# A change to a kernel

A Trainium2 kernel in raw Bass. Each change is traced through the code before it is run; then its result is given, and at the end why.

## The inputs

From the reference program:

~~~python
kernel_name = 'mk_decoder_postln_d1_seqx_r8_b02db5'
~~~

The reference program's inputs, by name, type and shape:

~~~text
x: float32 [64, 128, 128]
ctx_1024: float32 [64, 120, 128]
L0_attn_Wq: float32 [128, 128]
L0_attn_bq: float32 [128]
L0_attn_Wk: float32 [128, 128]
L0_attn_bk: float32 [128]
L0_attn_Wv: float32 [128, 128]
L0_attn_bv: float32 [128]
L0_attn_Wo: float32 [128, 128]
L0_attn_bo: float32 [128]
L0_attn_slopes: float32 [16]
L0_ffn_Wg: float32 [128, 8]
L0_ffn_W1: float32 [8, 128, 256]
L0_ffn_W2: float32 [8, 256, 128]
~~~

## The kernel

This version passes the check below. Parts that the changes do not touch are left out, as marked.

~~~python
from contextlib import ExitStack
import numpy as np
import concourse.bass as bass
from concourse import mybir
ACT = mybir.ActivationFunctionType
ALU = mybir.AluOpType
AX = mybir.AxisListType
# ... lines 8 to 13 stand in the diff
H, HD = 16, 8
NG, NC_ = 4, 4
E, F = 8, 256
T = B * S
CAP = max(1, T // E)
NT = T // P + E
# ... lines 20 to 32 stand in the diff
    with st:
        def sb(name, shape, dt=F32):
            return st.enter_context(nc.sbuf_tensor(name, shape, dt))
        def bank(name):
            return st.enter_context(nc.psum_tensor(name, [P, 512], F32))
        def sem(name):
            return st.enter_context(nc.semaphore(name))
# ... lines 40 to 54 stand in the diff
        x_sb = [sb(f"x_sb{u}", [P, P]) for u in range(2)]
# ... lines 56 to 68 stand in the diff
        mv1, mv2 = sb("mv1", [P, 2]), sb("mv2", [P, 2])
# ... lines 70 to 76 stand in the diff
        tok_a, tok_b, tok_c, prob = (sb(n, [P, B, E]) for n in ("tok_a", "tok_b", "tok_c", "prob"))
        ro_t, ro_u, weight = sb("ro_t", [P, B]), sb("ro_u", [P, B]), sb("weight", [P, B])
# ... lines 79 to 81 left out
        need, before = sb("need", [P, 1]), sb("before", [P, 1])
# ... lines 83 to 88 left out
        RS = 4
        row_stage = [sb(f"row_stage{i}", [P, ROW]) for i in range(RS)]
        pos_stage = [sb(f"pos_stage{i}", [P, 1], I32) for i in range(RS)]
        xs = [sb(f"xs{i}", [P, ROW]) for i in range(RS)]
        xs_t = [sb(f"xs_t{i}", [P, P]) for i in range(2)]
        hid = [sb(f"hid{i}", [P, F]) for i in range(2)]
        hid_t = sb("hid_t", [P, 2, P])
        y1 = sb("y1", [P, P])
        y2 = [sb(f"y2_{i}", [P, P]) for i in range(RS)]
# ... lines 98 to 106 stand in the diff
        dve_step gate_max_ready gate_exp gates_turned counted sel_turned ranked found searched bit_ready
        table_ready staged0 staged1 staged2 staged3 scattered0 scattered1 scattered2 scattered3 xs_in0 xs_in1 xs_in2 xs_in3
        xs_turned xs_t_ready hid_made hid_ready hid_turned hid_t_ready y_made y1_ready st3_ready mv3_ready ve3_ready
# ... lines 110 to 118 stand in the diff
         dve_step, gate_max_ready, gate_exp, gates_turned, counted, sel_turned, ranked, found, searched, bit_ready,
# ... lines 120 to 130 left out
        def ge(eng, semaphore, value):
            if not (isinstance(value, int) and value <= 0):
                eng.wait_ge(semaphore, value)
# ... lines 134 to 144 stand in the diff
                step(j, j % RS, lambda d: (j + d) // RS, j == 0, False)
            n = (NT - 1 - lead) // RS
            with eng.Fori(0, n) as i:
# ... lines 148 to 153 left out
        def _(sp):
            def front(n, u):
                sp.dma_start(xt_sb[u][:, :], xt[n]).then_inc(front_in[u], 16)
            def back(n, u):
                sp.dma_start(x_sb[u][:, :], x[n]).then_inc(back_in[u], 16)
# ... lines 159 to 184 stand in the diff
                sp.dma_start(xs[u][:, :], sorted_rows[bass.ts(j, P), :]).then_inc(xs_in[u], 16)
            for j in range(RS):
                load_rows(j, j)
            with sp.Fori(0, NT // RS - 1) as i:
                for u in range(RS):
                    j = i * RS + u
                    sp.wait_ge(y1_ready, j + 1)
                    sp.wait_ge(tok_ready, j + 1)
# ... lines 193 to 215 stand in the diff
                    pe.wait_ge(q_ready, b + 1)
                ge(pe, probs_ready, 4 * b + g - 3)
                r = slice(32 * g, 32 * g + 32)
                for c in range(NC_):
# ... lines 220 to 232 stand in the diff
                r = slice(32 * g, 32 * g + 32)
                for c in range(NC_):
# ... lines 235 to 255 stand in the diff
            def score2(p, u, loads):
                pe.wait_ge(back_in[u], loads * 48)
                pe.wait_ge(x1t_ready, p + 1)
                pe.matmul(slot[2][:, 0:SK], x1t[:, :], ct_sb[u][:, :], start=True, stop=True).then_inc(scored2, 1)
            def turn_p2(p):
                pe.wait_ge(p2_ready, p + 1)
                pe.transpose(slot[3][0:SK, :], p2[:, :], ident).then_inc(p2_turned, 1)
            def attend2(p, u):
                pe.wait_ge(p2t_ready, p + 1)
                pe.wait_ge(t1_ready, p + 1)
                pe.matmul(slot[0], p2t[:, :], c_sb[u][:, :], start=True, stop=True).then_inc(attended2, 1)
            def turn_x2(p):
                pe.wait_ge(x2_ready, p + 1)
                pe.transpose(slot[1], x2[:, :], ident).then_inc(x2_turned, 1)
            def gate(p):
                pe.wait_ge(x2t_ready, p + 1)
                pe.wait_ge(p2_ready, p + 1)
# ... lines 273 to 328 stand in the diff
            mm.then_inc(gates_turned, 1)
            def count(n, rhs, weights, dst):
                pe.wait_ge(searched, n)
                pe.matmul(dst, weights, rhs, start=True, stop=True).then_inc(counted, 1)
# ... lines 333 to 338 left out
            for b4 in range(4):
                mm = pe.transpose(score_bank[0][:, b4 * P:(b4 + 1) * P], ex_a[:, b4 * P:(b4 + 1) * P], ident)
            mm.then_inc(sel_turned, 1)
# ... lines 342 to 348 stand in the diff
                pe.transpose(score_bank[0][:, 0:P], xs[u4][:, 0:D], ident).then_inc(xs_turned, 1)
            def hidden(j, u2):
                e = pe.value_load(tile_ei[0:1, bass.ds(j, 1)], min_val=0, max_val=E - 1)
                pe.wait_ge(xs_t_ready, j + 1)
# ... lines 353 to 360 stand in the diff
                pe.matmul(y_bank[u2][:, 0:D], hid_t[:, 0, :], w2_sb[:, e, 0, :], start=True, stop=False)
                pe.matmul(y_bank[u2][:, 0:D], hid_t[:, 1, :], w2_sb[:, e, 1, :], start=False, stop=True).then_inc(y_made, 1)
            pe.wait_ge(table_ready, 1)
            turn_rows(0, 0, 1)
            def ffn(j, u4, turn, first, last):
                u2 = u4 % 2
# ... lines 367 to 377 left out
        def _(dve):
            steps = [0]
            def then(ins):
# ... lines 381 to 425 stand in the diff
                dve.tensor_tensor(t1[:, :], slot[0], x_plus_bias[u][:, :], ALU.add).then_inc(t1_ready, 1)
                dve.wait_ge(t1_ready, p + 1)
                dve.bn_stats(stats1[:, :], t1[:, :]).then_inc(st1_ready, 1)
                alone(dve)
                dve.wait_ge(st1_ready, p + 1)
                dve.bn_aggr(mv1[:, :], stats1[:, :]).then_inc(mv1_ready, 1)
            def norm1(p):
                dve.wait_ge(rstd1_ready, p + 1)
                dve.tensor_scalar(x1[:, :], t1[:, :], mv1[:, 0:1], rstd1[:, 0:1], ALU.subtract,
                                  ALU.mult).then_inc(x1_ready, 1)
            def row_max2(p):
                dve.wait_ge(scored2, p + 1)
                dve.tensor_reduce(neg_max2[:, :], slot[2][:, 0:SK], AX.X, ALU.max, negate=True).then_inc(max2_ready, 1)
            def residual2(p):
# ... lines 440 to 449 left out
                dve.bn_aggr(mv2[:, :], stats2[:, :]).then_inc(mv2_ready, 1)
            def norm2(p):
                dve.wait_ge(rstd2_ready, p + 1)
                dve.tensor_scalar(x2[:, :], t2[:, :], mv2[:, 0:1], rstd2[:, 0:1], ALU.subtract,
                                  ALU.mult).then_inc(x2_ready, 1)
# ... lines 455 to 493 stand in the diff
            then(dve.tensor_reduce(ro_t[:, :], logits[:, :, :], AX.X, ALU.max))
            dve.tensor_tensor(tok_a[:, :, :], logits[:, :, :], over_e(ro_t[:, :]), ALU.subtract).then_inc(gate_max_ready, 1)
# ... lines 496 to 505 left out
            base = steps[0]
# ... lines 507 to 585 left out
            def stage(t, r):
                dve.tensor_copy(row_stage[r][:, :], rows[:, t, :]).then_inc(staged[r], 1)
# ... lines 588 to 590 left out
            with dve.Fori(1, B // RS) as i:
                for r in range(RS):
                    dve.wait_ge(scattered[r], i * 16)
# ... lines 594 to 603 stand in the diff
                dve.wait_ge(y1_ready, j + 1)
                dve.bn_stats(stats3[:, :], y1[:, :]).then_inc(st3_ready, 1)
# ... lines 606 to 609 left out
                dve.tensor_scalar(y2[u4][:, :], y1[:, :], mv3[:, 0:1], rstd3[:, 0:1], ALU.subtract,
                                  ALU.mult).then_inc(y2_ready, 1)
# ... lines 612 to 616 left out
            hidden_rows(NT - 1)
# ... lines 618 to 634 stand in the diff
            def exp2(p):
                act.wait_ge(max2_ready, p + 1)
                nc.scalar.activation(p2[:, :], slot[2][:, 0:SK], ACT.Exp, bias=neg_max2[:, 0:1],
                                     accum_out=sum2[:, :]).then_inc(p2_ready, 1)
            def keep_p2t(p):
                act.wait_ge(p2_turned, p + 1)
                nc.scalar.activation(p2t[:, :], slot[3][0:SK, :], ACT.Copy).then_inc(p2t_ready, 1)
            def exp(b, g):
                act.wait_ge(rescored, 4 * b + g + 1)
                nc.scalar.activation(probs_t[:, g, :], score_bank[g][:, :], ACT.Exp).then_inc(probs_ready, 1)
# ... lines 645 to 671 stand in the diff
                act.wait_ge(xs_turned, j + 1)
                nc.scalar.activation(xs_t[u2][:, :], score_bank[0][:, 0:P], ACT.Copy).then_inc(xs_t_ready, 1)
            def gelu(j, u2):
                act.wait_ge(hid_made, j + 1)
                nc.scalar.activation(hid[u2][:, :], score_bank[2 + u2][:, 0:F], ACT.Gelu).then_inc(hid_ready, 1)
            keep_rows_t(0, 0)
            def ffn(j, u4, turn, first, last):
                u2 = u4 % 2
# ... lines 680 to 684 left out
        def _(pool):
# ... lines 686 to 692 left out
            def rstd(mv, ve, r, have, mid, done, n):
                pool.wait_ge(have, n)
                pool.tensor_tensor(ve[:, :], mv[:, 1:2], eps[:, :], ALU.add).then_inc(mid, 1)
                pool.wait_ge(mid, n)
                pool.tensor_tensor(r[:, :], ve[:, :], neg_half[:, :], ALU.pow).then_inc(done, 1)
            def add_bias(b, u, loads):
                pool.wait_ge(back_in[u], loads * 48)
                pool.tensor_tensor(x_plus_bias[u][:, :], x_sb[u][:, :], out_bias[:, :], ALU.add).then_inc(xb_ready, 1)
            def keep_row(p):
                alone(pool)
                pool.wait_ge(x2_ready, p + 1)
# ... lines 704 to 722 stand in the diff
                for r in range(RS):
# ... lines 724 to 743 left out
def constants():
    c = np.zeros((P, C_N), np.float32)
# ... lines 746 to 754 stand in the diff
    c[:, C_TRI:C_TRI + P] = p[:, None] < p[None, :]
    c[:, C_DESC:C_DESC + E] = E - np.arange(E)
    c[:, C_TILE:C_TILE + NT] = np.arange(NT)
# ... lines 758 to 783 stand in the diff
    nc = bacc.Bacc("TRN2", target_bir_lowering=False, num_devices=1)
    arrays = {f"in_{k}": np.ascontiguousarray(v) for k, v in arrays.items()}
# ... lines 786 to 790 left out
~~~

## The check

Each version is built for the chip and then run in the instruction-level simulator with its race detector on. The run must end, and the outputs must be finite and agree with the reference within bounds. A version can fail by a data race, a semaphore race, a deadlock, NaN or inf, wrong values, a read of memory that it has not written, or a refusal by the build. The simulator fills memory that was never written with NaN and refuses most reads of bytes that still belong to an earlier tile.

## Change 1, to the kernel above

~~~diff
--- before.py
+++ after.py
@@ -8,6 +8,7 @@
 F32 = mybir.dt.float32
 BF16 = mybir.dt.bfloat16
 I32 = mybir.dt.int32
+F32R = mybir.dt.float32r
 P = 128
 B, S, D = 64, 128, 128
 SK = 120
@@ -20,13 +21,16 @@
 ROW = D + 2
 EPS = 1e-5
 PROB_BITS = 30
-SLOPE_ROW, POS_ROW, MAX_ROW = HD, HD + 1, HD + 2
-C_ID, C_TQ, C_TK, C_SAME, C_BELOW, C_TRI = (i * P for i in range(6))
-C_DESC = 6 * P
+SLOPE_ROW, POS_ROW, MAX_ROW = 3 * HD, 3 * HD + 2, 3 * HD + 4
+VW = 5 * HD
+C_ID, C_TQ, C_KAUG, C_SAME, C_BELOW, C_TRI = (i * P for i in range(6))
+C_QH, C_QL, C_KH, C_KL = (6 * P + i * NC_ * P for i in range(4))
+C_V, C_D = (6 * P + 4 * NC_ * P + i * 2 * P for i in range(2))
+C_DESC = C_D + 2 * P
 C_TILE = C_DESC + E
 C_ONES = C_TILE + NT
-C_KONE = C_ONES + P
-C_TOK = C_KONE + 1
+C_LOW = C_ONES + P
+C_TOK = C_LOW + 1
 C_N = C_TOK + T // P
 def attention_ffn(nc, x, xt, ctx_in, ctxt, wq, wk, wv, wo, bq, bk, slopes, bv, bo, wg, w1, w2, consts, out):
     st = ExitStack()
@@ -40,15 +44,17 @@
         sorted_rows = nc.dram_tensor("sorted_rows", [NT * P, ROW], F32, kind="Internal").ap()
         cst = sb("cst", [P, C_N])
         ident = cst[:, C_ID:C_ID + P]
-        wq_sb, wk_sb, wo_sb = (sb(n, [P, NC_, P]) for n in ("wq_sb", "wk_sb", "wo_sb"))
-        wv_sb, wg_sb = sb("wv_sb", [P, P]), sb("wg_sb", [P, E])
+        wq_sb, wk_sb, wv_sb, wo_sb = (sb(n, [P, P]) for n in ("wq_sb", "wk_sb", "wv_sb", "wo_sb"))
+        wg_sb = sb("wg_sb", [P, E])
         w1_sb, w2_sb = sb("w1_sb", [P, E, F]), sb("w2_sb", [P, E, 2, D])
-        bq_sb, bk_sb, sl_sb = (sb(n, [P, NC_]) for n in ("bq_sb", "bk_sb", "sl_sb"))
+        bq_sb, bk_sb, sl_sb = sb("bq_sb", [P, 1]), sb("bk_sb", [P, 1]), sb("sl_sb", [P, NC_])
         bv_sb, bo_sb = sb("bv_sb", [P, 1]), sb("bo_sb", [1, P])
-        q_add, k_add = sb("q_add", [P, NC_, P]), sb("k_add", [P, NC_, P])
+        ident_r = sb("ident_r", [P, P], F32R)
+        spread = {n: sb(f"spread_{n}", [P, NC_, P], F32R) for n in ("qh", "ql", "kh", "kl")}
+        q_rows_added, k_rows_added = sb("q_rows_added", [P, NC_, P], F32R), sb("k_rows_added", [P, NC_, P], F32R)
+        aug, aug_h = sb("aug", [P, NC_, P]), sb("aug_h", [P, NC_, P], F32R)
         bv_wide, out_bias = sb("bv_wide", [P, P]), sb("out_bias", [P, P])
         tri_bf, ones_bf = sb("tri_bf", [P, P], BF16), sb("ones_bf", [P, P], BF16)
-        ones32 = cst[:, C_ONES:C_ONES + 32]
         neg_half, eps = sb("neg_half", [P, 1]), sb("eps", [P, 1])
         blank_row = sb("blank_row", [P, ROW])
         xt_sb = [sb(f"xt_sb{u}", [P, P]) for u in range(2)]
@@ -56,13 +62,16 @@
         c_sb = [sb(f"c_sb{u}", [SK, P]) for u in range(2)]
         ct_sb = [sb(f"ct_sb{u}", [P, SK]) for u in range(2)]
         x_plus_bias = [sb(f"x_plus_bias{u}", [P, P]) for u in range(2)]
-        qt = [sb(f"qt{u}", [P, NC_, P]) for u in range(2)]
-        kt = [sb(f"kt{u}", [P, NC_, P]) for u in range(2)]
-        v_sb = [sb(f"v_sb{u}", [P, P]) for u in range(2)]
-        q_less_max = sb("q_less_max", [P, NC_, P])
-        neg_max = sb("neg_max", [P, NC_, P])
+        q_hi, q_lo, k_hi, k_lo = (sb(n, [P, P], F32R) for n in ("q_hi", "q_lo", "k_hi", "k_lo"))
+        qt = [sb(f"qt{u}", [P, NC_, P], F32R) for u in range(2)]
+        kt = [sb(f"kt{u}", [P, NC_, P], F32R) for u in range(2)]
+        v_sb = [sb(f"v_sb{u}", [P, H, VW]) for u in range(2)]
+        q_less_max = sb("q_less_max", [P, NC_, P], F32R)
+        neg_max = sb("neg_max", [P, NG, NC_])
+        max_rows = sb("max_rows", [P, NC_, P], F32R)
         probs_t = sb("probs_t", [P, NG, 512])
-        den_rec, heads_out = sb("den_rec", [P, 512]), sb("heads_out", [P, NC_, P])
+        sums = sb("sums", [P, 2, P])
+        den_rec, heads_out = sb("den_rec", [P, P]), sb("heads_out", [P, P])
         t1, x1, t2, x2 = (sb(n, [P, P]) for n in ("t1", "x1", "t2", "x2"))
         x1t, x2t, p2, p2t = sb("x1t", [P, P]), sb("x2t", [P, P]), sb("p2", [P, SK]), sb("p2t", [SK, P])
         stats1, stats2 = sb("stats1", [P, 6]), sb("stats2", [P, 6])
@@ -70,7 +79,8 @@
         ve1, ve2, rstd1, rstd2 = (sb(n, [P, 1]) for n in ("ve1", "ve2", "rstd1", "rstd2"))
         neg_max2, sum2, rec2 = (sb(n, [P, 1]) for n in ("neg_max2", "sum2", "rec2"))
         rows = sb("rows", [P, B, ROW])
-        proj_bank, pv_bank, den_bank, tail_bank = (bank(n) for n in ("proj_bank", "pv_bank", "den_bank", "tail_bank"))
+        proj_bank, query_bank, value_bank, tail_bank = (
+            bank(n) for n in ("proj_bank", "query_bank", "value_bank", "tail_bank"))
         score_bank = [bank(f"score_bank{g}") for g in range(NG)]
         slot = [tail_bank[:, i * P:(i + 1) * P] for i in range(4)]
         logits = sb("logits", [P, B, E])
@@ -98,9 +108,9 @@
         tok_i = [sb(f"tok_i{i}", [P, 1], I32) for i in range(RS)]
         stats3, mv3, ve3, rstd3 = sb("stats3", [P, 6]), sb("mv3", [P, 2]), sb("ve3", [P, 1]), sb("rstd3", [P, 1])
         names = """weights_in prep blank_made front_in0 front_in1 back_in0 back_in1 blanks_out
-        k_proj q_proj v_proj scored max_turned rescored pv_done projected x1_turned scored2 p2_turned
+        qkv_made k_spread q_spread scored max_added rescored summed compacted projected x1_turned scored2 p2_turned
         attended2 x2_turned gated bias_made
-        k_ready q_ready max_ready qm_ready den_ready heads_ready t1_ready st1_ready mv1_ready x1_ready
+        hi_ready lo_ready k_ready q_ready max_ready max_hi_ready max_lo_ready qm_ready sums_ready den_ready heads_ready t1_ready st1_ready mv1_ready x1_ready
         max2_ready rec2_ready t2_ready st2_ready mv2_ready x2_ready logits_ready
         x1t_ready p2_ready v_ready p2t_ready probs_ready x2t_ready
         xb_ready ve1_ready rstd1_ready ve2_ready rstd2_ready row_kept
@@ -110,9 +120,10 @@
         rstd3_ready y2_ready tok_ready out_stored0 out_stored1 out_stored2 out_stored3""".split()
         s = {n: sem(n) for n in names}
         (weights_in, prep, blank_made, front_in0, front_in1, back_in0, back_in1, blanks_out,
-         k_proj, q_proj, v_proj, scored, max_turned, rescored, pv_done, projected, x1_turned, scored2, p2_turned,
+         qkv_made, k_spread, q_spread, scored, max_added, rescored, summed, compacted, projected, x1_turned, scored2,
+         p2_turned,
          attended2, x2_turned, gated, bias_made,
-         k_ready, q_ready, max_ready, qm_ready, den_ready, heads_ready, t1_ready, st1_ready, mv1_ready, x1_ready,
+         hi_ready, lo_ready, k_ready, q_ready, max_ready, max_hi_ready, max_lo_ready, qm_ready, sums_ready, den_ready, heads_ready, t1_ready, st1_ready, mv1_ready, x1_ready,
          max2_ready, rec2_ready, t2_ready, st2_ready, mv2_ready, x2_ready, logits_ready,
          x1t_ready, p2_ready, v_ready, p2t_ready, probs_ready, x2t_ready,
          xb_ready, ve1_ready, rstd1_ready, ve2_ready, rstd2_ready, row_kept,
@@ -134,11 +145,15 @@
         def alone(eng):
             eng.wait_ge(weights_in, N_WEIGHTS)
         def batches(eng, step):
-            step(0, 0, lambda d: d // 2, True, False)
-            with eng.Fori(0, (B - 2) // 2) as i:
+            def peeled(b):
+                step(b, b % 2, lambda d: (b + d) // 2, (b + 1 < B, b < B, 1 <= b <= B, b >= 2))
+            for b in range(3):
+                peeled(b)
+            with eng.Fori(0, (B - 4) // 2) as i:
                 for u in range(2):
-                    step(i * 2 + (1 + u), (1 + u) % 2, lambda d: i + (1 + u + d) // 2, False, False)
-            step(B - 1, (B - 1) % 2, lambda d: (B - 1 + d) // 2, False, True)
+                    step(i * 2 + (3 + u), (3 + u) % 2, lambda d: i + (3 + u + d) // 2, (True,) * 4)
+            for b in range(B - 1, B + 2):
+                peeled(b)
         def tiles(eng, step):
             lead = RS + 1
             for j in range(lead):
@@ -159,26 +174,25 @@
                 sp.dma_start(c_sb[u][:, :], ctx_in[n]).then_inc(back_in[u], 16)
                 sp.dma_start(ct_sb[u][:, :], ctxt[n]).then_inc(back_in[u], 16)
             front(0, 0)
+            back(0, 0)
             front(1, 1)
-            back(0, 0)
             back(1, 1)
-            sp.wait_ge(q_proj, 1)
+            sp.wait_ge(qkv_made, 1)
             front(2, 0)
+            sp.wait_ge(qkv_made, 2)
+            front(3, 1)
+            def turn(b, u):
+                sp.wait_ge(attended2, b - 1)
+                sp.wait_ge(xb_ready, b - 1)
+                back(b, u)
+                if not isinstance(b, int) or b + 2 < B:
+                    sp.wait_ge(qkv_made, b + 1)
+                    front(b + 2, u)
             with sp.Fori(0, (B - 4) // 2) as i:
                 for v in range(2):
-                    b, u = i * 2 + (1 + v), (1 + v) % 2
-                    sp.wait_ge(q_proj, b + 1)
-                    front(b + 2, u)
-                    sp.wait_ge(attended2, b)
-                    sp.wait_ge(xb_ready, b)
-                    back(b + 1, 1 - u)
-            for b in (B - 3, B - 2):
-                if b + 2 < B:
-                    sp.wait_ge(q_proj, b + 1)
-                    front(b + 2, b % 2)
-                sp.wait_ge(attended2, b)
-                sp.wait_ge(xb_ready, b)
-                back(b + 1, (b + 1) % 2)
+                    turn(i * 2 + (2 + v), v)
+            turn(B - 2, 0)
+            turn(B - 1, 1)
             for r in range(RS):
                 sp.wait_ge(scattered[r], 16 * (B // RS))
             def load_rows(j, u):
@@ -193,23 +207,28 @@
                     load_rows(j + RS, u)
         @block.tensor
         def _(pe):
-            def project_k(n, u, loads):
+            def project(n, u, loads):
                 pe.wait_ge(front_in[u], loads * 16)
-                ge(pe, q_ready, n)
+                ge(pe, k_ready, n)
+                pe.matmul(proj_bank[:, 0:P], wk_sb[:, :], xt_sb[u][:, :], start=True, stop=True)
+                pe.matmul(proj_bank[:, P:2 * P], wq_sb[:, :], xt_sb[u][:, :], start=True, stop=True)
+                pe.matmul(proj_bank[:, 2 * P:3 * P], xt_sb[u][:, :], wv_sb[:, :], start=True,
+                          stop=True).then_inc(qkv_made, 1)
+            def spread_rows(dst, added, hi, lo, to_hi, to_lo):
                 for c in range(NC_):
-                    mm = pe.matmul(proj_bank[:, c * P:(c + 1) * P], wk_sb[:, c, :], xt_sb[u][:, :], start=True, stop=True)
-                mm.then_inc(k_proj, 1)
-            def project_v(n, u):
-                ge(pe, v_ready, n)
-                pe.matmul(den_bank[:, 0:P], xt_sb[u][:, :], wv_sb[:, :], start=True, stop=True).then_inc(v_proj, 1)
-            def project_q(n, u):
-                if isinstance(n, int) and n == 0:
-                    pe.wait_ge(k_ready, 1)
-                else:
-                    pe.wait_ge(qm_ready, n)
-                for c in range(NC_):
-                    mm = pe.matmul(proj_bank[:, c * P:(c + 1) * P], wq_sb[:, c, :], xt_sb[u][:, :], start=True, stop=True)
-                mm.then_inc(q_proj, 1)
+                    pe.matmul(dst[:, c * P:(c + 1) * P], to_hi[:, c, :], hi[:, :], start=(c == 0), stop=False,
+                              skip_group_check=True)
+                    pe.matmul(dst[:, c * P:(c + 1) * P], to_lo[:, c, :], lo[:, :], start=False, stop=False,
+                              skip_group_check=True)
+                return pe.matmul(dst[:, :], ident_r[:, :], added[:, :, :], start=False, stop=True,
+                                 skip_group_check=True)
+            def spread_keys(n):
+                pe.wait_ge(lo_ready, n + 1)
+                spread_rows(proj_bank, k_rows_added, k_hi, k_lo, spread["kh"], spread["kl"]).then_inc(k_spread, 1)
+            def spread_queries(n):
+                pe.wait_ge(lo_ready, n + 1)
+                ge(pe, qm_ready, n)
+                spread_rows(query_bank, q_rows_added, q_hi, q_lo, spread["qh"], spread["ql"]).then_inc(q_spread, 1)
             def score(b, u, g):
                 if g == 0:
                     pe.wait_ge(k_ready, b + 1)
@@ -220,13 +239,12 @@
                     mm = pe.matmul(score_bank[g][:, c * P:(c + 1) * P], qt[u][r, c, :], kt[u][r, c, :],
                                    start=True, stop=True, tile_position=(32 * g, 0))
                 mm.then_inc(scored, 1)
-            def turn_max(b, last):
-                pe.wait_ge(max_ready, 4 * b + 4)
-                if not last:
-                    pe.wait_ge(k_ready, b + 2)
+            def add_max(b):
+                pe.wait_ge(max_lo_ready, b + 1)
                 for c in range(NC_):
-                    mm = pe.transpose(proj_bank[:, c * P:(c + 1) * P], neg_max[:, c, :], ident)
-                mm.then_inc(max_turned, 1)
+                    mm = pe.matmul(query_bank[:, c * P:(c + 1) * P], max_rows[:, c, :], ident_r[:, :], start=False,
+                                   stop=True, skip_group_check=True)
+                mm.then_inc(max_added, 1)
             def rescore(b, u, g):
                 if g == 0:
                     pe.wait_ge(qm_ready, b + 1)
@@ -235,21 +253,28 @@
                     mm = pe.matmul(score_bank[g][:, c * P:(c + 1) * P], kt[u][r, c, :], q_less_max[r, c, :],
                                    start=True, stop=True, tile_position=(32 * g, 0))
                 mm.then_inc(rescored, 1)
-            def values(b, u, g, values_kept=0):
-                if g == 0:
-                    ge(pe, heads_ready, b)
-                    pe.wait_ge(v_ready, values_kept)
-                pe.wait_ge(probs_ready, 4 * b + g + 1)
-                r = slice(32 * g, 32 * g + 32)
-                pe.matmul(pv_bank[r, :], v_sb[u][:, r], probs_t[:, g, :], start=True, stop=True,
-                          tile_position=(0, 32 * g))
-                pe.matmul(den_bank[r, :], ones32, probs_t[:, g, :], start=True, stop=True,
-                          tile_position=(0, 32 * g)).then_inc(pv_done, 1)
+            def sum_values(p, u):
+                pe.wait_ge(probs_ready, 4 * p + 4)
+                for c in range(NC_):
+                    w = slice(HD, VW) if c % 2 == 0 else slice(0, VW - HD)
+                    q = slice((c // 2) * P, (c // 2 + 1) * P)
+                    for g in range(NG):
+                        r = slice(32 * g, 32 * g + 32)
+                        mm = pe.matmul(value_bank[r, q], v_sb[u][:, NC_ * g + c, w],
+                                       probs_t[:, g, c * P:(c + 1) * P], start=(c % 2 == 0), stop=(c % 2 == 1),
+                                       tile_position=(0, 32 * g))
+                mm.then_inc(summed, 1)
+            def compact(p):
+                pe.wait_ge(sums_ready, p + 1)
+                for i, base in enumerate((C_V, C_D)):
+                    for t in range(2):
+                        mm = pe.matmul(value_bank[:, (2 + i) * P:(3 + i) * P], cst[:, base + t * P:base + (t + 1) * P],
+                                       sums[:, t, :], start=(t == 0), stop=(t == 1))
+                mm.then_inc(compacted, 1)
             def project_out(p):
                 pe.wait_ge(heads_ready, p + 1)
-                for c in range(NC_):
-                    mm = pe.matmul(slot[0], heads_out[:, c, :], wo_sb[:, c, :], start=(c == 0), stop=(c == NC_ - 1))
-                mm.then_inc(projected, 1)
+                ge(pe, logits_ready, p)
+                pe.matmul(slot[0], heads_out[:, :], wo_sb[:, :], start=True, stop=True).then_inc(projected, 1)
             def turn_x1(p):
                 pe.wait_ge(x1_ready, p + 1)
                 pe.transpose(slot[1], x1[:, :], ident).then_inc(x1_turned, 1)
@@ -273,56 +298,49 @@
                 pe.matmul(slot[2][:, 0:E], x2t[:, :], wg_sb[:, :], start=True, stop=True).then_inc(gated, 1)
             pe.wait_ge(weights_in, N_WEIGHTS)
             pe.wait_ge(prep, 1)
-            for c in range(NC_):
-                pe.matmul(slot[0], bv_wide[:, :], wo_sb[:, c, :], start=(c == 0), stop=False)
+            pe.matmul(slot[0], bv_wide[:, :], wo_sb[:, :], start=True, stop=False)
             pe.matmul(slot[0], cst[0:1, C_ONES:C_ONES + P], bo_sb[:, :], start=False, stop=True).then_inc(bias_made, 1)
             pe.wait_ge(prep, 2)
-            project_k(0, 0, 1)
-            project_v(0, 0)
-            project_q(0, 0)
-            def step(b, u, half, first, last):
-                p, n = b - 1, b + 1
-                score(b, u, 0)
-                if not first:
-                    project_out(p)
-                score(b, u, 1)
-                if not last:
-                    project_k(n, 1 - u, half(1) + 1)
-                    project_v(n, 1 - u)
-                score(b, u, 2)
-                if not first:
-                    turn_x1(p)
-                score(b, u, 3)
-                if not first:
-                    score2(p, 1 - u, half(-1) + 1)
-                turn_max(b, last)
-                if not first:
-                    turn_p2(p)
-                rescore(b, u, 0)
-                if not first:
-                    attend2(p, 1 - u)
-                rescore(b, u, 1)
-                values(b, u, 0, b + 1 if last else b + 2)
-                if not last:
-                    project_q(n, 1 - u)
-                if not first:
-                    turn_x2(p)
-                rescore(b, u, 2)
-                values(b, u, 1)
-                if not first:
-                    gate(p)
-                rescore(b, u, 3)
-                values(b, u, 2)
-                values(b, u, 3)
+            project(0, 0, 1)
+            spread_keys(0)
+            spread_queries(0)
+            def step(b, u, half, stages):
+                proj, sco, val, tail = stages
+                n, p, t, w = b + 1, b - 1, b - 2, 1 - u
+                if tail:
+                    project_out(t)
+                if sco:
+                    for g in range(NG):
+                        score(b, u, g)
+                if val:
+                    sum_values(p, w)
+                if tail:
+                    turn_x1(t)
+                    score2(t, u, half(-2) + 1)
+                if proj:
+                    project(n, w, half(1) + 1)
+                if sco:
+                    add_max(b)
+                if val:
+                    compact(p)
+                if tail:
+                    turn_p2(t)
+                if proj:
+                    spread_keys(n)
+                if sco:
+                    rescore(b, u, 0)
+                    rescore(b, u, 1)
+                if tail:
+                    attend2(t, u)
+                if sco:
+                    rescore(b, u, 2)
+                    rescore(b, u, 3)
+                if proj:
+                    spread_queries(n)
+                if tail:
+                    turn_x2(t)
+                    gate(t)
             batches(pe, step)
-            p, u = B - 1, (B - 1) % 2
-            project_out(p)
-            turn_x1(p)
-            score2(p, u, B // 2)
-            turn_p2(p)
-            attend2(p, u)
-            turn_x2(p)
-            gate(p)
             pe.wait_ge(found, 1)
             for b4 in range(4):
                 mm = pe.transpose(score_bank[0][:, b4 * P:(b4 + 1) * P], ex_b[:, b4 * P:(b4 + 1) * P], ident)
@@ -342,7 +360,7 @@
             pe.wait_ge(found, 3)
             pe.matmul(score_bank[1][:, :], tri_bf[:, :], onehot_bf[:, :, :], start=True, stop=True)
             pe.matmul(score_bank[2][:, :], ones_bf[:, :], onehot_bf[:, :, :], start=True, stop=True).then_inc(ranked, 1)
-            y_bank = [den_bank, proj_bank]
+            y_bank = [tail_bank, proj_bank]
             h_bank = [score_bank[2], score_bank[3]]
             def turn_rows(j, u4, loads):
                 pe.wait_ge(xs_in[u4], loads * 16)
@@ -353,8 +371,8 @@
                 pe.matmul(h_bank[u2][:, 0:F], xs_t[u2][:, :], w1_sb[:, e, :], start=True, stop=True).then_inc(hid_made, 1)
             def turn_hidden(j, u2):
                 pe.wait_ge(hid_ready, j + 1)
-                pe.transpose(pv_bank[:, 0:P], hid[u2][:, 0:P], ident)
-                pe.transpose(pv_bank[:, P:2 * P], hid[u2][:, P:2 * P], ident).then_inc(hid_turned, 1)
+                pe.transpose(value_bank[:, 0:P], hid[u2][:, 0:P], ident)
+                pe.transpose(value_bank[:, P:2 * P], hid[u2][:, P:2 * P], ident).then_inc(hid_turned, 1)
             def back_to_rows(j, u2):
                 e = pe.value_load(tile_ei[0:1, bass.ds(j, 1)], min_val=0, max_val=E - 1)
                 pe.wait_ge(hid_t_ready, j + 1)
@@ -381,45 +399,52 @@
                 steps[0] += 1
                 ins.then_inc(dve_step, 1)
                 dve.wait_ge(dve_step, steps[0])
-            then(dve.memset(neg_max[:, :, :], 0.0))
+            for u in range(2):
+                then(dve.memset(v_sb[u][:, :, :], 0.0))
+                then(dve.memset(v_sb[u][:, :, 3 * HD:4 * HD], 1.0))
+            then(dve.memset(max_rows[:, :, :].bitcast(F32), 0.0))
             dve.wait_ge(weights_in, N_WEIGHTS)
             then(dve.memset(bv_wide[:, :], 0.0))
             dve.tensor_scalar(bv_wide[:, :], bv_wide[:, :], bv_sb[:, 0:1], None, ALU.add).then_inc(prep, 1)
             then(dve.tensor_scalar(bq_sb[:, :], bq_sb[:, :], HD ** -0.5, None, ALU.mult))
-            then(dve.tensor_tensor(bq_sb[:, :], bq_sb[:, :], sl_sb[:, :], ALU.add))
-            then(dve.tensor_scalar(bk_sb[:, :], bk_sb[:, :], cst[:, C_KONE:C_KONE + 1], None, ALU.add))
+            then(dve.tensor_copy(ident_r[:, :], ident))
+            for name, at in (("qh", C_QH), ("ql", C_QL), ("kh", C_KH), ("kl", C_KL)):
+                then(dve.tensor_copy(spread[name][:, :, :],
+                                     cst[:, at:at + NC_ * P].rearrange("p (c r) -> p c r", c=NC_)))
             for c in range(NC_):
-                then(dve.tensor_scalar(q_add[:, c, :], cst[:, C_TQ:C_TQ + P], bq_sb[:, c:c + 1], None, ALU.mult))
-                then(dve.tensor_scalar(k_add[:, c, :], cst[:, C_TK:C_TK + P], bk_sb[:, c:c + 1], None, ALU.mult))
+                then(dve.tensor_copy(k_rows_added[:, c, :], cst[:, C_KAUG:C_KAUG + P]))
+                then(dve.tensor_scalar(aug[:, c, :], cst[:, C_TQ:C_TQ + P], sl_sb[:, c:c + 1], None, ALU.mult))
+            then(dve.tensor_scalar(aug_h[:, :, :], aug[:, :, :], cst[:, C_LOW:C_LOW + 1], None, ALU.mult))
+            then(dve.tensor_tensor(q_rows_added[:, :, :], aug[:, :, :], aug_h[:, :, :].bitcast(F32), ALU.subtract))
             then(dve.tensor_copy(tri_bf[:, :], cst[:, C_TRI:C_TRI + P]))
             then(dve.memset(ones_bf[:, :], 1.0))
-            dve.tensor_scalar(wq_sb[:, :, :], wq_sb[:, :, :], HD ** -0.5, None, ALU.mult).then_inc(prep, 1)
+            dve.tensor_scalar(wq_sb[:, :], wq_sb[:, :], HD ** -0.5, None, ALU.mult).then_inc(prep, 1)
             dve.wait_ge(bias_made, 1)
             dve.tensor_copy(out_bias[:, :], slot[0]).then_inc(prep, 1)
-            def k_rows(n, u):
-                dve.wait_ge(k_proj, n + 1)
-                dve.tensor_tensor(kt[u][:, :, :], proj_bank[:, :].rearrange("p (c t) -> p c t", c=NC_), k_add[:, :, :],
-                                  ALU.add).then_inc(k_ready, 1)
-            def q_rows(n, u):
-                dve.wait_ge(q_proj, n + 1)
-                dve.tensor_tensor(qt[u][:, :, :], proj_bank[:, :].rearrange("p (c t) -> p c t", c=NC_), q_add[:, :, :],
-                                  ALU.add).then_inc(q_ready, 1)
+            def low_parts(n):
+                dve.wait_ge(hi_ready, n + 1)
+                dve.scalar_tensor_tensor(k_lo[:, :], proj_bank[:, 0:P], bk_sb[:, 0:1], k_hi[:, :].bitcast(F32),
+                                         ALU.add, ALU.subtract)
+                dve.scalar_tensor_tensor(q_lo[:, :], proj_bank[:, P:2 * P], bq_sb[:, 0:1], q_hi[:, :].bitcast(F32),
+                                         ALU.add, ALU.subtract).then_inc(lo_ready, 1)
             def row_max(b, g):
                 dve.wait_ge(scored, 4 * b + g + 1)
-                if g == 0:
-                    ge(dve, max_turned, b)
-                dve.tensor_reduce(neg_max[:, :, 32 * g + MAX_ROW], score_bank[g][:, :].rearrange("p (c k) -> p c k", c=NC_),
+                dve.tensor_reduce(neg_max[:, g, :], score_bank[g][:, :].rearrange("p (c k) -> p c k", c=NC_),
                                   AX.X, ALU.max, negate=True).then_inc(max_ready, 1)
-            def q_with_max(b, u):
-                dve.wait_ge(max_turned, b + 1)
-                dve.tensor_tensor(q_less_max[:, :, :], proj_bank[:, :].rearrange("p (c t) -> p c t", c=NC_),
-                                  qt[u][:, :, :], ALU.add).then_inc(qm_ready, 1)
-            def normalise(b):
-                dve.wait_ge(pv_done, 4 * b + 4)
-                dve.reciprocal(den_rec[:, :], den_bank[:, :]).then_inc(den_ready, 1)
-                dve.wait_ge(den_ready, b + 1)
-                dve.tensor_tensor(heads_out[:, :, :], pv_bank[:, :].rearrange("p (c t) -> p c t", c=NC_),
-                                  den_rec[:, :].rearrange("p (c t) -> p c t", c=NC_), ALU.mult).then_inc(heads_ready, 1)
+            max_view = max_rows[:, :, :].rearrange("p c (g r) -> p g c r", g=NG)
+            def split_max(b):
+                dve.wait_ge(max_ready, 4 * b + 4)
+                ge(dve, max_added, b)
+                dve.tensor_copy(max_view[:, :, :, MAX_ROW], neg_max[:, :, :]).then_inc(max_hi_ready, 1)
+                dve.wait_ge(max_hi_ready, b + 1)
+                dve.tensor_tensor(max_view[:, :, :, MAX_ROW + 1], neg_max[:, :, :],
+                                  max_view[:, :, :, MAX_ROW].bitcast(F32), ALU.subtract).then_inc(max_lo_ready, 1)
+            def normalise(p):
+                dve.wait_ge(compacted, p + 1)
+                dve.reciprocal(den_rec[:, :], value_bank[:, 3 * P:4 * P]).then_inc(den_ready, 1)
+                dve.wait_ge(den_ready, p + 1)
+                dve.tensor_tensor(heads_out[:, :], value_bank[:, 2 * P:3 * P], den_rec[:, :],
+                                  ALU.mult).then_inc(heads_ready, 1)
             def residual1(p, u):
                 dve.wait_ge(projected, p + 1)
                 dve.wait_ge(xb_ready, p + 1)
@@ -455,39 +480,32 @@
             def keep_logits(p):
                 dve.wait_ge(gated, p + 1)
                 dve.tensor_copy(logits[:, p, :], slot[2][:, 0:E]).then_inc(logits_ready, 1)
-            k_rows(0, 0)
-            q_rows(0, 0)
-            def step(b, u, half, first, last):
-                p, n = b - 1, b + 1
-                row_max(b, 0)
-                if not first:
-                    residual1(p, 1 - u)
-                row_max(b, 1)
-                if not last:
-                    k_rows(n, 1 - u)
-                row_max(b, 2)
-                if not first:
-                    norm1(p)
-                row_max(b, 3)
-                if not first:
-                    row_max2(p)
-                q_with_max(b, u)
-                if not first:
-                    residual2(p)
-                if not last:
-                    q_rows(n, 1 - u)
-                if not first:
-                    norm2(p)
-                    keep_logits(p)
-                normalise(b)
+            low_parts(0)
+            def step(b, u, half, stages):
+                proj, sco, val, tail = stages
+                n, p, t = b + 1, b - 1, b - 2
+                if tail:
+                    residual1(t, u)
+                if sco:
+                    row_max(b, 0)
+                    row_max(b, 1)
+                if tail:
+                    norm1(t)
+                if sco:
+                    row_max(b, 2)
+                    row_max(b, 3)
+                    split_max(b)
+                if tail:
+                    row_max2(t)
+                if proj:
+                    low_parts(n)
+                if val:
+                    normalise(p)
+                if tail:
+                    residual2(t)
+                    norm2(t)
+                    keep_logits(t)
             batches(dve, step)
-            p, u = B - 1, (B - 1) % 2
-            residual1(p, u)
-            norm1(p)
-            row_max2(p)
-            residual2(p)
-            norm2(p)
-            keep_logits(p)
             def over_e(a):
                 return a.unsqueeze(2).broadcast_to([P, B, E])
             dve.wait_ge(logits_ready, B)
@@ -594,10 +612,10 @@
                     stage(i * RS + r, r)
             def hidden_rows(j):
                 dve.wait_ge(hid_turned, j + 1)
-                dve.tensor_copy(hid_t[:, :, :], pv_bank[:, 0:F].rearrange("p (c t) -> p c t", c=2)).then_inc(hid_t_ready, 1)
+                dve.tensor_copy(hid_t[:, :, :], value_bank[:, 0:F].rearrange("p (c t) -> p c t", c=2)).then_inc(hid_t_ready, 1)
             def ffn_norm(j, u4, stores):
                 dve.wait_ge(y_made, j + 1)
-                dve.scalar_tensor_tensor(y1[:, :], [den_bank, proj_bank][u4 % 2][:, 0:D], xs[u4][:, D:D + 1], xs[u4][:, 0:D], ALU.mult,
+                dve.scalar_tensor_tensor(y1[:, :], [tail_bank, proj_bank][u4 % 2][:, 0:D], xs[u4][:, D:D + 1], xs[u4][:, 0:D], ALU.mult,
                                          ALU.add).then_inc(y1_ready, 1)
                 ge(dve, out_stored[u4], stores * 16)
                 dve.tensor_copy(tok_i[u4][:, :], xs[u4][:, D + 1:D + 2]).then_inc(tok_ready, 1)
@@ -618,17 +636,37 @@
             ffn_norm(NT - 1, (NT - 1) % RS, (NT - 1) // RS)
         @block.scalar
         def _(act):
-            for dst, src in ((cst[:, :], consts), (wq_sb[:, :, :], wq), (wk_sb[:, :, :], wk), (wv_sb[:, :], wv),
-                             (wo_sb[:, :, :], wo), (bq_sb[:, :], bq), (bk_sb[:, :], bk), (sl_sb[:, :], slopes),
+            for dst, src in ((cst[:, :], consts), (wq_sb[:, :], wq), (wk_sb[:, :], wk), (wv_sb[:, :], wv),
+                             (wo_sb[:, :], wo), (bq_sb[:, :], bq), (bk_sb[:, :], bk), (sl_sb[:, :], slopes),
                              (bv_sb[:, :], bv), (bo_sb[:, :], bo), (wg_sb[:, :], wg),
                              (w1_sb[:, 0:4, :], w1[0:4].rearrange("e d f -> d e f")),
                              (w1_sb[:, 4:8, :], w1[4:8].rearrange("e d f -> d e f")),
                              (w2_sb[:, :, 0, :], w2[:, 0:P, :].rearrange("e f d -> f e d")),
                              (w2_sb[:, :, 1, :], w2[:, P:F, :].rearrange("e f d -> f e d"))):
                 act.dma_start(dst, src).then_inc(weights_in, 16)
-            def keep_v(n, u):
-                act.wait_ge(v_proj, n + 1)
-                nc.scalar.activation(v_sb[u][:, :], den_bank[:, 0:P], ACT.Copy).then_inc(v_ready, 1)
+            def high_parts(n, u):
+                act.wait_ge(qkv_made, n + 1)
+                nc.scalar.activation(k_hi[:, :], proj_bank[:, 0:P], ACT.Identity, bias=bk_sb[:, 0:1])
+                nc.scalar.activation(q_hi[:, :], proj_bank[:, P:2 * P], ACT.Identity, bias=bq_sb[:, 0:1])
+                nc.scalar.activation(v_sb[u][:, :, HD:2 * HD],
+                                     proj_bank[:, 2 * P:3 * P].rearrange("p (h d) -> p h d", h=H),
+                                     ACT.Copy).then_inc(hi_ready, 1)
+            def keep_keys(n, u):
+                act.wait_ge(k_spread, n + 1)
+                nc.scalar.activation(kt[u][:, :, :], proj_bank[:, :].rearrange("p (c t) -> p c t", c=NC_),
+                                     ACT.Copy).then_inc(k_ready, 1)
+            def keep_queries(n, u):
+                act.wait_ge(q_spread, n + 1)
+                nc.scalar.activation(qt[u][:, :, :], query_bank[:, :].rearrange("p (c t) -> p c t", c=NC_),
+                                     ACT.Copy).then_inc(q_ready, 1)
+            def keep_less_max(b):
+                act.wait_ge(max_added, b + 1)
+                nc.scalar.activation(q_less_max[:, :, :], query_bank[:, :].rearrange("p (c t) -> p c t", c=NC_),
+                                     ACT.Copy).then_inc(qm_ready, 1)
+            def keep_sums(p):
+                act.wait_ge(summed, p + 1)
+                nc.scalar.activation(sums[:, :, :], value_bank[:, 0:2 * P].rearrange("p (t q) -> p t q", t=2),
+                                     ACT.Copy).then_inc(sums_ready, 1)
             def keep_x1t(p):
                 act.wait_ge(x1_turned, p + 1)
                 nc.scalar.activation(x1t[:, :], slot[1], ACT.Copy, scale=D ** -0.5).then_inc(x1t_ready, 1)
@@ -645,27 +683,35 @@
             def keep_x2t(p):
                 act.wait_ge(x2_turned, p + 1)
                 nc.scalar.activation(x2t[:, :], slot[1], ACT.Copy).then_inc(x2t_ready, 1)
-            keep_v(0, 0)
-            def step(b, u, half, first, last):
-                p, n = b - 1, b + 1
-                if not last:
-                    keep_v(n, 1 - u)
-                if not first:
-                    keep_x1t(p)
-                    exp2(p)
-                    keep_p2t(p)
-                exp(b, 0)
-                exp(b, 1)
-                if not first:
-                    keep_x2t(p)
-                exp(b, 2)
-                exp(b, 3)
+            act.wait_ge(prep, 2)
+            high_parts(0, 0)
+            keep_keys(0, 0)
+            keep_queries(0, 0)
+            def step(b, u, half, stages):
+                proj, sco, val, tail = stages
+                n, p, t, w = b + 1, b - 1, b - 2, 1 - u
+                if tail:
+                    keep_x1t(t)
+                if val:
+                    keep_sums(p)
+                if tail:
+                    exp2(t)
+                if proj:
+                    high_parts(n, w)
+                if sco:
+                    keep_less_max(b)
+                if tail:
+                    keep_p2t(t)
+                if proj:
+                    keep_keys(n, w)
+                if sco:
+                    for g in range(NG):
+                        exp(b, g)
+                if proj:
+                    keep_queries(n, w)
+                if tail:
+                    keep_x2t(t)
             batches(act, step)
-            p = B - 1
-            keep_x1t(p)
-            exp2(p)
-            keep_p2t(p)
-            keep_x2t(p)
             act.wait_ge(gate_max_ready, 1)
             nc.scalar.activation(tok_b[:, :, :], tok_a[:, :, :], ACT.Exp).then_inc(gate_exp, 1)
             def keep_rows_t(j, u2):
@@ -704,19 +750,17 @@
                 pool.tensor_copy(rows[:, p, 0:D], x2[:, :]).then_inc(row_kept, 1)
             pool.wait_ge(weights_in, N_WEIGHTS)
             pool.wait_ge(prep, 3)
-            def step(b, u, half, first, last):
-                p = b - 1
-                if not first:
-                    rstd(mv1, ve1, rstd1, mv1_ready, ve1_ready, rstd1_ready, p + 1)
-                add_bias(b, u, half(0) + 1)
-                if not first:
-                    rstd(mv2, ve2, rstd2, mv2_ready, ve2_ready, rstd2_ready, p + 1)
-                    keep_row(p)
+            def step(b, u, half, stages):
+                proj, sco, val, tail = stages
+                p, t = b - 1, b - 2
+                if tail:
+                    rstd(mv1, ve1, rstd1, mv1_ready, ve1_ready, rstd1_ready, t + 1)
+                if val:
+                    add_bias(p, 1 - u, half(-1) + 1)
+                if tail:
+                    rstd(mv2, ve2, rstd2, mv2_ready, ve2_ready, rstd2_ready, t + 1)
+                    keep_row(t)
             batches(pool, step)
-            p = B - 1
-            rstd(mv1, ve1, rstd1, mv1_ready, ve1_ready, rstd1_ready, p + 1)
-            rstd(mv2, ve2, rstd2, mv2_ready, ve2_ready, rstd2_ready, p + 1)
-            keep_row(p)
             pool.wait_ge(blanks_out, 16 * NT)
             last_slot = pool.to_reg(NT * P - 1)
             with pool.Fori(2, 2 * (B // RS) + 2, 2) as both:
@@ -746,9 +790,19 @@
     p = np.arange(P)
     row = p % 32
     c[:, C_ID:C_ID + P] = np.eye(P)
-    c[:, C_TQ:C_TQ + P] = np.where((row == POS_ROW)[:, None], -p[None, :], 1)
-    c[:, C_TK:C_TK + P] = np.where((row == SLOPE_ROW)[:, None], p[None, :], 1)
-    c[:, C_KONE] = (row == SLOPE_ROW) | (row == POS_ROW) | (row == MAX_ROW)
+    c[:, C_TQ:C_TQ + P] = np.where(((row == POS_ROW) | (row == POS_ROW + 1))[:, None], -p[None, :], 1)
+    c[:, C_KAUG:C_KAUG + P] = np.where(((row == SLOPE_ROW) | (row == SLOPE_ROW + 1))[:, None], p[None, :],
+                                       ((row >= POS_ROW) & (row < MAX_ROW + 2))[:, None])
+    c[:, C_LOW] = (row == SLOPE_ROW + 1) | (row == POS_ROW + 1)
+    g, r = p // 32, p % HD
+    third = row // HD
+    for base, thirds in ((C_QH, (0, 1)), (C_QL, (2,)), (C_KH, (0, 2)), (C_KL, (1,))):
+        for t in range(NC_):
+            c[32 * g + HD * t + r, base + P * t + p] = np.isin(third, thirds)
+    for base, up in ((C_V, 0), (C_D, 2 * HD)):
+        for t in range(2):
+            mine = row // (2 * HD) == t
+            c[(32 * g + up + row % (2 * HD))[mine], base + P * t + p[mine]] = 1
     same = p[:, None] % E == p[None, :] % E
     c[:, C_SAME:C_SAME + P] = same
     c[:, C_BELOW:C_BELOW + P] = same & (p[:, None] < p[None, :])
@@ -758,26 +812,17 @@
     c[:, C_ONES:C_ONES + P] = 1
     c[:, C_TOK:C_TOK + T // P] = p[:, None] + P * np.arange(T // P)[None, :]
     return c
-def by_group(rows):
-    w = rows.reshape(NG, NC_, HD, *rows.shape[1:])
-    out = np.zeros((NG, 32, NC_, *rows.shape[1:]), rows.dtype)
-    out[:, :HD] = np.moveaxis(w, 1, 2)
-    return out.reshape(P, NC_, *rows.shape[1:])
 def kernel(**inputs):
     import concourse.bacc as bacc
     from concourse.bass_utils import run_bass_kernel_spmd
     a = {k: np.asarray(v) for k, v in inputs.items()}
     x, ctx = a["x"], a["ctx_1024"]
     slopes = np.zeros((NG, 32, NC_), np.float32)
-    slopes[:, SLOPE_ROW] = slopes[:, POS_ROW] = a["L0_attn_slopes"].reshape(NG, NC_)
-    wo_t = np.zeros((NG, NC_, HD, NC_, D), np.float32)
-    for c in range(NC_):
-        wo_t[:, c, :, c] = a["L0_attn_Wo"].T.reshape(NG, NC_, HD, D)[:, c]
+    slopes[:, SLOPE_ROW:POS_ROW + 2] = a["L0_attn_slopes"].reshape(NG, 1, NC_)
     arrays = {
         "x": x, "xt": x.transpose(0, 2, 1), "ctx": ctx, "ctxt": ctx.transpose(0, 2, 1),
-        "wq": by_group(a["L0_attn_Wq"]).transpose(2, 1, 0), "wk": by_group(a["L0_attn_Wk"]).transpose(2, 1, 0),
-        "wv": a["L0_attn_Wv"].T, "wo": wo_t.reshape(P, NC_, D),
-        "bq": by_group(a["L0_attn_bq"]), "bk": by_group(a["L0_attn_bk"]), "slopes": slopes.reshape(P, NC_),
+        "wq": a["L0_attn_Wq"].T, "wk": a["L0_attn_Wk"].T, "wv": a["L0_attn_Wv"].T, "wo": a["L0_attn_Wo"].T,
+        "bq": a["L0_attn_bq"].reshape(P, 1), "bk": a["L0_attn_bk"].reshape(P, 1), "slopes": slopes.reshape(P, NC_),
         "bv": a["L0_attn_bv"].reshape(P, 1), "bo": a["L0_attn_bo"].reshape(1, P),
         "wg": a["L0_ffn_Wg"], "w1": a["L0_ffn_W1"], "w2": a["L0_ffn_W2"], "consts": constants(),
     }
~~~

### Trace

1. Hunks in order.
- Constants: F32R added. SLOPE_ROW=24, POS_ROW=26, MAX_ROW=28, VW=40. New columns C_QH..C_KL, C_V, C_D, C_LOW; C_TK and C_KONE go.
- Buffers: weights become [P,P]. New spread, ident_r, aug, hi/lo parts, max_rows, sums, v_sb [P,16,40]. PSUM names become proj, query, value, tail.
- Semaphores renamed. `batches` gets three peeled steps at each end. SP loads move to `turn`.
- PE: project, spread, add_max, sum_values, compact. DVE: low_parts, split_max, normalise. ACT: high_parts and the keeps. Pool: add_bias one batch later.
- FFN uses tail_bank and value_bank. Host layouts change.

2. Loop trips, B=64. Peeled b=0 gives (T,T,F,F), b=1 (T,T,T,F), b=2 all true. Fori runs 30 trips, b=3..62, all true; at b=62, n=63. Then b=63 has no proj, b=64 only val and tail, b=65 only tail with t=63. `i + (3+u+d)//2` equals (b+d)//2 for b=2i+3+u. Every stage covers 0..63 once.

3. SP. front 0..3 and back 0,1 come first, then `turn(b)` for 2..61 in the loop, then 62 and 63. front(61+2) is the last front. back(b) waits `attended2 >= b-1` and `xb_ready >= b-1`, so c, ct and x of batch b-2 have been read. front(b+2) waits `qkv_made >= b+1`, so xt of b has been read. Could this hang? PE step b needs front(b+1), issued in turn(b-1) after attend2(b-3), which is PE step b-1. Pool add_bias(b-1) needs back(b-1), after attend2(b-3) and add_bias(b-3). Both are earlier. The 48-per-load waits also hold: score2 and add_bias pass their wait before the next load is released.

4. proj_bank. project(n) waits `k_ready >= n`, keep_keys(n-1). ACT high_parts waits qkv_made; DVE low_parts waits hi_ready; spread_keys waits lo_ready; keep_keys waits k_spread. Readers of the bank are one after another, so no collision. k_hi and k_lo are single buffers: ACT writes them for n after qkv_made n+1, and PE's spread_queries(n-1) precedes project(n). MATMULs complete in program order by the Trainium skill "TensorE: Matmul & The Clock Gate". The first two activations carry no increment; hi_ready sits on the third in ACT's strict FIFO. The same shape is used for k_lo before q_lo.

5. query_bank flags. The first matmul, c=0, has start=True and clears the whole bank's bits; c=1..3 hi overwrite, lo adds, and the identity matmul adds over 512 columns with all bits set. add_max adds again with start=False. The Trainium skill "PSUM — Partial Sum Buffer" gives this first idiom. keep_queries(b) has read before add_max(b), since score waits q_ready and max_lo_ready follows scored. spread_queries(n) waits `qm_ready >= n`, so keep_less_max(n-1) has finished. Accumulation is sound.

6. value_bank. Do open groups clear one another? c=0 starts in quadrants 0..3, c=1 stops each; c=2 then starts the second 128 columns when the first are closed. Groups simultaneously open are in different quadrants, which the same PSUM page calls independent. compact writes columns 256..511 after sums_ready. sum_values(p) follows project_out(p-1), which waits heads_ready p, so normalise(p-1) has read the bank.

7. Window arithmetic. Even c takes columns 8..39: v at rows 0..7, ones at 16..23. Odd c takes 0..31: v at 8..15, ones at 24..31. C_V maps output row 32g+row from 32g+row%16 in half row//16; C_D adds 16. Row 20 of a group, c=2, picks half 1 row 4: v of c=2. Denominator row 20 is right too. heads_out is then channel order 8h+d, matching `Wo.T`.

8. Score values. q thirds are (qh, qh, ql), k thirds (kh, kl, kh), giving qh·kh+qh·kl+ql·kh. Rows 24,25: slope hi/lo times key position; rows 26,27: -token·slope hi/lo times 1; rows 28,29: 0 at first, later -max hi/lo, with k=1. Rows 30,31: zero both sides. C_LOW on rows 25,27 subtracts the rounded part there; on 24,26 the copy rounds. Bias enters hi and lo alike, and bq and wq are both scaled before prep 2, for which ACT and PE wait.

9. First reads of new memory. max_rows is zeroed, only columns 28,29 per group are rewritten after `max_added >= b`. v_sb columns outside 8..15 are memset twice with waits. neg_max is fully written by four row_max; split_max waits 4b+4. spread, ident_r, aug and added rows are written through `then`. No NaN source appears.

10. Reuse of double buffers. v_sb[w] for n=b+1 is written after project(n), which follows sum_values(b-1) on PE. kt and qt of n follow k_spread/q_spread, after rescore(b-1). probs_t of b follows rescore(b), after sum_values(b-1). x_plus_bias(p) is after mv1 of p-1, so residual1(p-2) has read it. Heads, p2t, x1t and x2t are also behind later PE work.

11. Deadlock across orders at middle b=10. PE: out(8), score(10), sum(9), turn_x1(8), score2(8), project(11), add_max(10), compact(9), turn_p2(8), spread_keys(11), rescore, attend2(8). ACT: x1t(8), sums(9), exp2(8), high(11), less_max(10), p2t(8), keys(11), exp(10), queries(11), x2t(8). exp2 needs row_max2(8), which DVE reaches after split_max(10), fed by earlier scores. low_parts(11) precedes normalise(9), whose compact does not wait on it. No cycle. In tail_bank, score2 waits x1t_ready, turn_p2 waits p2_ready, attend2 waits p2t_ready and t1_ready, and project_out waits logits_ready, so its users alternate.

12. Legality and space. Eight banks exactly. F32R operands are paired in each matmul that uses them; DVE reads them bitcast to F32. The max_rows memset through a F32 view is zero, exact in either format; whether the builder objects the Trainium skill does not say. A 3-D moving operand with a 2-D output also occurs with onehot_bf. Growth is about 22 KiB: constants 10, spread 8, aug 4, v_sb 4, parts and others, less weights and denominators; the printed buffers come to well under 208 KiB. Uses of old names in omitted lines cannot be seen.

13. Forecast: a pass. The riskiest new access is the unflagged accumulation of add_max into query_bank, closed by `ge(pe, qm_ready, n)` and the single start at c=0. Remaining doubt lies in float32r rounding and builder rules.

Verdict before the run: it passes the check (chance of passing: 77 in 100).

### Result

The version passed the check.

## Why change 1 passed

A near version failed with a data race:

~~~text
PsumBankConflict: PSUM bank conflict (core 0): DVE READ(tail_bank) and the earlier PE WRITE(tail_bank) both use PSUM bank 3, partitions 0-31, and nothing orders them: the earlier instruction is PE instruction #242 and engine DVE is only synchronized with PE instructions through #241.
Prior Instruction I-506 :  PE Matmult wait:S[heads_ready]>=R[PE_tmp_503] out=[dt.float32@tail_bank_set:[[512, 128], [1, 128]]] in=[dt.float32@wo_sb_set:[[128, 128], [1, 128]], dt.float32@heads_out_set:[[128, 128], [1, 128]]] start_tensor_calc=True stop_tensor_calc=True tile_size=(128, 128) tile_position=(0, 0)  update:S[projected]++1
[cut]
~~~

From that version to this one:

~~~diff
--- before.py
+++ after.py
@@ -274,4 +274,5 @@
             def project_out(p):
                 pe.wait_ge(heads_ready, p + 1)
+                ge(pe, logits_ready, p)
                 pe.matmul(slot[0], heads_out[:, :], wo_sb[:, :], start=True, stop=True).then_inc(projected, 1)
             def turn_x1(p):
~~~

The easiest place to break is `tail_bank`. DVE now runs `normalise(p)` before `keep_logits(t)`, where t = p - 1. `heads_ready` therefore reaches p + 1 while `keep_logits(p - 1)` may still be reading `slot[2]`. PE's `project_out(p)` then writes `slot[0]` of the same bank.

`ge(pe, logits_ready, p)` closes this, because the count reaches p only when `keep_logits(p - 1)` has completed. That read sits in the preceding DVE step and needs nothing from `project_out(p)`, so no cycle forms.

The near version differs by that line alone. Its message names the PE matmul that waits on `heads_ready`, reads `heads_out_set` and `wo_sb_set` and increments `projected`, which is `project_out`. The message does not name the DVE read by its line. It is likely `keep_logits`: its wait on `gated` covers PE through the gate matmul, just before `project_out`.

The kernel before the change ran `keep_logits(p)` ahead of `normalise(b)`, so `heads_ready` alone carried the order.

The deciding rule stands in the message and in the Trainium skill "PSUM — Partial Sum Buffer": two engines need an order per bank and quadrant, even at different columns.

On a chip. No chip run of this version is shown, and a pass in the simulator leaves that open.

The trace in hindsight. The forecast was right. Step 11 decided it with "project_out waits logits_ready", but gave no count and did not show that `heads_ready` fails to cover `keep_logits`. Step 13 instead ranked `add_max` into `query_bank` as riskiest; its accumulation argument holds.

Step 9 is false in "v_sb columns outside 8..15 are memset twice": the zero memset covers all 40 columns once, and only columns 24..31 get a second memset, to 1.0. Its finding of no NaN source stands. Step 4 is loose in "ACT writes them for n": ACT writes `k_hi`, while DVE's `low_parts` writes `k_lo` after `hi_ready`. The order it concludes holds for both, since `hi_ready` itself follows `qkv_made`.

The pass settles the doubts in steps 12 and 13 about the `bitcast(F32)` memset, the builder's rules and float32r rounding within the bounds. Step 12's space verdict rested partly on buffers in omitted lines; its growth of about 22 KiB recounts correctly.

To carry over. When software pipelining moves a PSUM read behind the increment that used to follow it on the same engine, check whether the next writer of that bank still waits for the read, even where the columns differ.
